# A change to a kernel

A Trainium2 kernel in raw Bass. Each change is traced through the code before it is run; then its result is given, and at the end why.

## The inputs

From the reference program:

~~~python
kernel_name = 'mk_gnn_resnorm_d4_gnn_r16_9a7dcf'
~~~

The reference program's inputs, by name, type and shape:

~~~text
x: float32 [6250, 128]
src: int32 [100000]
dst: int32 [100000]
edge_attr_128: float32 [100000, 128]
edge_weight: float32 [100000]
L0_gnn_W1: float32 [128, 64]
L0_gnn_b1: float32 [64]
L0_gnn_W2: float32 [64, 128]
L0_gnn_b2: float32 [128]
L1_gnn_W: float32 [128, 128]
L1_gnn_b: float32 [128]
L2_gnn_enc_W: float32 [128, 128]
L2_gnn_enc_b: float32 [128]
L2_gnn_W1: float32 [5, 128, 256]
L2_gnn_b1: float32 [5, 256]
L2_gnn_bn1_g: float32 [5, 256]
L2_gnn_bn1_b: float32 [5, 256]
L2_gnn_W2: float32 [5, 256, 128]
L2_gnn_b2: float32 [5, 128]
L2_gnn_bn_g: float32 [5, 128]
L2_gnn_bn_b: float32 [5, 128]
L3_gnn_Wq1: float32 [128, 128]
L3_gnn_bq1: float32 [128]
L3_gnn_Wk1: float32 [128, 128]
L3_gnn_bk1: float32 [128]
L3_gnn_Wv1: float32 [128, 128]
L3_gnn_bv1: float32 [128]
L3_gnn_We1: float32 [1, 128]
L3_gnn_Ws1: float32 [128, 128]
L3_gnn_bs1: float32 [128]
L3_gnn_Wq2: float32 [128, 128]
L3_gnn_bq2: float32 [128]
L3_gnn_Wk2: float32 [128, 128]
L3_gnn_bk2: float32 [128]
L3_gnn_Wv2: float32 [128, 128]
L3_gnn_bv2: float32 [128]
L3_gnn_We2: float32 [1, 128]
L3_gnn_Ws2: float32 [128, 128]
L3_gnn_bs2: float32 [128]
~~~

## The kernel

This version passes the check below. Parts that the changes do not touch are left out, as marked.

~~~python
import concourse.bass as bass
import concourse.mybir as mybir
from contextlib import ExitStack
F32 = mybir.dt.float32
I32 = mybir.dt.int32
BF16 = mybir.dt.bfloat16
I16 = mybir.dt.int16
U8 = mybir.dt.uint8
ALU = mybir.AluOpType
ACT = mybir.ActivationFunctionType
AX = mybir.AxisListType
P = 128
N, E, D, HID = 6250, 100000, 128, 64
LAYERS, HEADS, HEAD = 5, 4, 32
EDGE_TILES = -(-E // P)
NODE_TILES = -(-N // P)
WINDOWS = NODE_TILES + 1
COLS = WINDOWS * P
GROUP = 4
RING = 4
PAIRS = -(-(EDGE_TILES + NODE_TILES - 1) // (GROUP * RING)) * GROUP * RING
GROUPS = PAIRS // GROUP
ROUNDS = GROUPS // RING
KBLOCKS = -(-(PAIRS + 2 * GROUP) // P)
KCOLS = KBLOCKS * P
CHUNK = 400
CHUNKS = COLS // CHUNK
FULL = N // CHUNK
LOT = 16
SHEAVES = 24
CANDIDATES = E // (LOT * P)
SPAN = 256
MARCH = LOT + NODE_TILES - 1
LEGS = 8
LEG = MARCH // LEGS
HELD = 4
# ... lines 37 to 42 stand in the diff
PLACES = (0, 1, 3, 4, 5, 7)
PER = len(PLACES)
BODY = 2 * PER
LEAD = LOOSE - SHEAVES * PER
QUEUE = SHEAVES * LOT
QBLOCKS = QUEUE // P
assert CANDIDATES - (N - 1) // SPAN >= SHEAVES and SHEAVES % 2 == 0 and QUEUE % P == 0
assert LEAD >= DRAWS - 1 and BODY % DRAWS == 0 and BODY % DEEP == 0 and LCOLS >= (LOOSE + 2) * BUNCH
assert MARCH == LEGS * LEG and LEGS == 8 and LOT == 2 * LEG and HELD == 4
assert (DRAWS + 2 * DEEP) * BUNCH <= 3 * RING * GROUP
BLOCK_STEP = 3 * HID * 2
TILE_STEP = P * 4
UNIT = 8
# ... lines 56 to 60 left out
assert 2 * LEAD == (NODE_TILES + 1) // TURN
# ... lines 62 to 68 left out
assert sum(SPANS) == GROUPS and all(b == a + FRESH for a, b in zip(SPANS, SPANS[1:]))
# ... lines 70 to 75 left out
        self.sem = ctx.enter_context(nc.semaphore(name))
        self.base = credit
        self.credit = credit
    def at(self, n):
        return self.base + n
    def passed(self, n):
        self.base += n
class Ctx:
    pass
def _setup(ctx, nc):
# ... lines 86 to 101 left out
    c.gbuf, c.ebuf, c.sel = (
# ... lines 103 to 105 left out
    c.idx = sb("idx", [P, RING, GROUP], I32)
    c.pick = sb("pick", [P, DRAWS, BUNCH], I32)
    c.pairs = sb("pairs", [P, 3 * KCOLS])
    c.srcK = c.pairs[:, 0:KCOLS].bitcast(I32)
# ... lines 110 to 114 left out
    c.srcL = c.pairs[:, 0:LCOLS].bitcast(I32)
# ... lines 116 to 143 left out
    def gate(name, credit=CREDIT):
# ... lines 145 to 147 left out
    c.index = gate("index")
    c.select = gate("select")
    c.joined = gate("joined")
    c.message = gate("message")
    c.product = gate("product")
# ... lines 153 to 165 left out
    c.tick_act = gate("tick_act")
    c.tick_dve = gate("tick_dve")
    c.tick_pool = gate("tick_pool")
# ... lines 169 to 197 left out
    c.fetched = [gate(f"fetched{i}", 0) for i in range(SHELVES)]
    c.stowed = [gate(f"stowed{i}", 0) for i in range(SHELVES)]
    c.drawing = [gate(f"drawing{i}", 0) for i in range(DRAWS)]
    c.sheaf = [gate(f"sheaf{i}", 0) for i in range(2)]
    c.row = [gate(f"row{i}", 0) for i in range(4)]
    c.gathered = [gate(f"gathered{i}", 0) for i in range(RING)]
# ... lines 204 to 206 left out
    c.spilled = [gate(f"spilled{i}", 0) for i in range(RING)]
# ... lines 208 to 215 left out
def _hold(eng, gate, n, tick=None):
    v = gate.at(n)
    eng.wait_ge(gate.sem, v)
    if tick is not None and not isinstance(v, int):
        eng.sem_inc(tick.sem, 1)
def _loop(eng, first, end):
    return eng.bass.Fori(first, end, engines=[eng.engine], hint_back_edge=True, head_slot={eng.engine: 0})
# ... lines 223 to 269 left out
def _walk(c, ins, dram):
# ... lines 271 to 365 left out
    with nc.psum_tensor("hidden_ps", [P, 4, 512], F32) as hidden_ps, nc.Block() as block:
        @block.tensor
        def _(e):
            e.wait_ge(c.stored[0].sem, c.stored[0].at(0))
            e.wait_ge(c.stored[1].sem, c.stored[1].at(0))
            for k in range(CHUNKS):
                e.wait_ge(c.chunked.sem, c.chunked.at(k - 3))
                e.matmul(hidden_ps[0:HID, k % 4, 0:CHUNK], c.W1g[:, :], c.A[:, k * CHUNK:(k + 1) * CHUNK],
                         start=True, stop=True).then_inc(c.product.sem, 1)
        @block.scalar
        def _(e):
            for k in range(CHUNKS):
                e.wait_ge(c.product.sem, c.product.at(k + 1))
                e.copy(c.E[0:HID, k * CHUNK:(k + 1) * CHUNK], hidden_ps[0:HID, k % 4, 0:CHUNK]
                       ).then_inc(c.chunked.sem, 1)
        @block.sync
        def _(e):
            for g in c.stored + c.spilled:
# ... lines 384 to 389 left out
            e.dma_start(c.nRow[:, :], dram.n.rearrange("(a x) -> a x", a=1)).then_inc(c.moved.sem, 16)
            e.wait_ge(c.moved.sem, c.moved.at(64))
        @block.gpsimd
        def _(e):
            tiles = c.idx[:, :, :].rearrange("p a b -> p (a b)")
            _small(c, e, c.small_pool, 1, lambda: e.tensor_copy(tiles[:, 0:KBLOCKS], edge_i))
# ... lines 396 to 401 stand in the diff
            for t in range(3):
                c.gathered[t].passed(16 * KBLOCKS)
                e.wait_ge(c.gathered[t].sem, c.gathered[t].at(0))
    c.moved.passed(64)
    c.product.passed(CHUNKS)
    c.chunked.passed(CHUNKS)
    size = P * KBLOCKS
    short = c.B[:, 4096:4096 + size // 2].bitcast(I16)
    with nc.psum_tensor("rel_ps", [P, 1024], F32) as rel_ps, nc.psum_tensor("src_ps", [P, 1024], F32) as src_ps, \
# ... lines 411 to 425 left out
        with nc.Block() as block:
# ... lines 427 to 441 left out
            def _(e):
                e.wait_ge(c.small_pe.sem, c.small_pe.at(1))
                e.tensor_copy(c.relK[:, :], rel_ps[:, 0:KCOLS])
                e.tensor_copy(c.srcK[:, :], src_ps[:, 0:KCOLS])
# ... lines 446 to 459 left out
def _lots(c, ins, dram, attr, sorted_attr):
    nc = c.nc
    B, C, R = c.B, c.C[:, :], c.rings
# ... lines 463 to 465 left out
    begin, span, good, before, base, mine = (B[:, 1280 + 64 * i:1280 + 64 * i + n] for i in range(6))
    begin, span, good, before, base = (t[:, 0:CANDIDATES] for t in (begin, span, good, before, base))
# ... lines 468 to 496 left out
    pick = c.F[:, 3968:4096].bitcast(BF16)
# ... lines 498 to 536 left out
    with counting, nc.psum_tensor(c.name("ends"), [P, 512], F32) as ps, nc.psum_tensor(c.name("count"), [P, 512], F32) as count_ps, \
            nc.psum_tensor(c.name("spread"), [P, 2, 512], F32) as spread_ps, nc.Block() as block_:
        @block_.tensor
        def _(e):
# ... lines 541 to 550 left out
            last.then_inc(c.product.sem, 1)
# ... lines 552 to 561 left out
        def _(e):
# ... lines 563 to 566 left out
            e.copy(flipped[:, 0:4 * P], flip_ps[:, 0, :]).then_inc(c.chunked.sem, 1)
            e.copy(flipped[:, 4 * P:KCOLS], flip_ps[:, 1, 0:KCOLS - 4 * P]).then_inc(c.chunked.sem, 1)
            e.wait_ge(c.product.sem, c.product.at(1))
            e.copy(degrees[0:NODE_TILES, :], hist[0:NODE_TILES, 0, 0:P]).then_inc(c.chunked.sem, 1)
# ... lines 571 to 573 left out
        def _(e):
# ... lines 575 to 605 left out
            step(lambda: e.tensor_tensor(cube(g1, QBLOCKS, CANDIDATES), deep(before, QBLOCKS, CANDIDATES),
# ... lines 607 to 611 left out
            step(lambda: e.tensor_tensor(cube(g1, SHEAVES, CANDIDATES), deep(before, SHEAVES, CANDIDATES),
# ... lines 613 to 641 left out
    for g in (c.turned, c.product, c.rooted):
        g.passed(1)
    with nc.Block() as block_:
# ... lines 645 to 658 left out
                        ).then_inc(c.loaded.sem, 16)
            e.wait_ge(c.moved.sem, c.moved.at(64))
        @block_.gpsimd
        def _(e):
            tiles = c.idx[:, :, :].rearrange("p a b -> p (a b)")
            _small(c, e, c.small_pool, 1, lambda: e.tensor_copy(tiles[:, 0:LBLOCKS], edge_i))
# ... lines 665 to 670 stand in the diff
            for t in range(2):
                c.gathered[t].passed(16 * blocks)
                e.wait_ge(c.gathered[t].sem, c.gathered[t].at(0))
        @block_.vector
        def _(e):
            D = c.D
# ... lines 677 to 685 left out
    size = LBLOCKS * P
    with nc.psum_tensor(c.name("rel"), [P, 4, 512], F32) as ps:
        with nc.Block() as block_:
            @block_.vector
            def _(e):
# ... lines 691 to 702 left out
                e.tensor_copy(c.srcL, ps[:, 1, :])
# ... lines 704 to 732 left out
    shelves = _shelves(C, 2048, UNIT, 4)
# ... lines 734 to 738 left out
    with nc.psum_tensor(c.name("ranks"), [P, 4, 512], F32) as ps, \
# ... lines 740 to 820 left out
        def _(e):
            e.iota(far_s, [[0, per], [P, steps]], base=P, channel_multiplier=0, allow_small_or_imprecise_dtypes=True
                   ).then_inc(c.joined.sem, 1)
            e.iota(lane, [[LOT, per], [0, steps]], base=0, channel_multiplier=0, allow_small_or_imprecise_dtypes=True
                   ).then_inc(c.joined.sem, 1)
# ... lines 826 to 837 left out
    top, into, gate, by_p = (B[:, 1280 + i * 1152:1280 + i * 1152 + SHEAVES * steps] for i in range(4))
# ... lines 839 to 842 left out
    shelves = _shelves(D, 1024, UNIT, 4)
# ... lines 844 to 849 left out
    with nc.psum_tensor(c.name("first"), [P, 512], F32) as first_ps, \
# ... lines 851 to 876 left out
        def _(e):
# ... lines 878 to 888 left out
            e.wait_ge(c.joined.sem, c.joined.at(2))
# ... lines 890 to 916 left out
        def _(e):
            _stow(c, e, AHEAD * UNIT, BESIDE, shelves)
# ... lines 919 to 922 left out
    _stowed(c, BESIDE, shelves)
    c.moved.passed(16)
    c.joined.passed(2)
    c.told.passed(4)
    c.small_pe.passed(4)
def _shelves(t, at, size, count):
    return [t[:, at + k * size * D:at + (k + 1) * size * D].rearrange("p (a x) -> p a x", x=D) for k in range(count)]
def _fetch(c, e, first, k, shelves):
    b, use = k % len(shelves), k // len(shelves)
    size = shelves[b].shape[1]
    if use > 0:
# ... lines 934 to 939 stand in the diff
    for k in range(count):
        b, use = k % len(shelves), k // len(shelves)
        size = shelves[b].shape[1]
        at = first + k * size
        e.wait_ge(c.fetched[b].sem, c.fetched[b].at(16 * size * (use + 1)))
        e.dma_start(c.sorted_attr[at // LOT, :, at % LOT:at % LOT + size, :], shelves[b]).then_inc(c.stowed[b].sem, 16)
    for b in range(min(len(shelves), count)):
        e.wait_ge(c.stowed[b].sem, c.stowed[b].at(16 * len(range(b, count, len(shelves)))))
def _stowed(c, count, shelves):
    for b, shelf in enumerate(shelves):
        uses = len(range(b, count, len(shelves)))
        c.fetched[b].passed(16 * shelf.shape[1] * uses)
        c.stowed[b].passed(16 * uses)
class Fill:
    def __init__(self, c, count, shelves):
        self.c, self.count, self.shelves = c, count, shelves
        self.first = c.filled
        c.filled += count * FILL
    def fetch(self, e):
        for k in range(self.count):
            _fetch(self.c, e, self.first, k, self.shelves)
    def stow(self, e):
        _stow(self.c, e, self.first, self.count, self.shelves)
    def done(self):
        _stowed(self.c, self.count, self.shelves)
def _bunch(nc, eng, row, q, top, why, groups=1):
    return nc.values_load_multi_w_load_instructions(
        row[0:1, bass.ds(q * BUNCH, groups * BUNCH)], engines=[eng.engine], min_val=0, max_val=top,
        skip_runtime_bounds_check_because=why)[1]
def _words_one(nc, eng, row, k):
    return nc.values_load_multi_w_load_instructions(
        row[0:1, bass.ds(k, 1)], engines=[eng.engine], min_val=0, max_val=COLS - SPAN,
        skip_runtime_bounds_check_because="clamped when it was made")[1][0]
def _words(nc, eng, row, q, top, why, groups=1):
    return nc.values_load_multi_w_load_instructions(
        row[0:1, bass.ds(q * GROUP, groups * GROUP)], engines=[eng.engine], min_val=0, max_val=top,
# ... lines 976 to 978 left out
def _converse(c, table, query, agg, odd, score, spill, dram, x, skip, offset, spare, weights=()):
    nc = c.nc
    cell = D + 2 * HEADS
    size = RING * GROUP * 2 * D
    most = SPANS[-1] * GROUP * HEADS
    room = c.DE[:, WINDOWS * cell:2 * COLS]
    gbuf = room[:, 0:size].rearrange("p (a b x) -> p a b x", a=RING, b=GROUP)
# ... lines 986 to 991 left out
    value, turn = (c.gbuf[:, 2 * i:2 * i + 2, :, :] for i in range(2))
# ... lines 993 to 1015 left out
        at = PAIRS * HEADS + most + 4
        return c.F[:, at:at + seq(k) + 1]
    def run(k):
        at = PAIRS * HEADS + 2 * most + 5
# ... lines 1020 to 1030 left out
    with nc.psum_tensor(c.name("part"), [P, 2, GROUP, 2 * P], F32) as part, \
# ... lines 1032 to 1036 left out
        def _(e):
            def store(i, g):
                e.wait_ge(c.gathered[g].sem, c.gathered[g].at(16 * GROUP * (i + 1)))
                e.dma_start(spill[bass.ds(i * RING + g, 1), :, :, :].rearrange("a p r f -> (a p) r f"),
                            gbuf[:, g, :, D:2 * D]).then_inc(c.spilled[g].sem, 16)
            def load(i, g):
                q = i * RING + g
                e.wait_ge(c.blended.sem, c.blended.at(q - 1))
                e.dma_start(value[:, g % 2, :, :], spill[bass.ds(q, 1), :, :, :].rearrange("a p r f -> (a p) r f")
# ... lines 1046 to 1054 left out
            with _loop(e, *rounds(0)) as i:
                for g in range(RING):
                    store(i, g)
            for k in range(1, last + 1):
# ... lines 1059 to 1063 left out
                for g in range(RING):
                    e.wait_ge(c.spilled[g].sem, c.spilled[g].at(16 * begin))
                with _loop(e, begin + FRESH // RING, end) as i:
# ... lines 1067 to 1069 left out
            for g in range(RING):
                e.wait_ge(c.spilled[g].sem, c.spilled[g].at(16 * ROUNDS))
            e.wait_ge(c.blended.sem, c.blended.at(STARTS[last]))
            e.wait_ge(c.product.sem, c.product.at(GROUPS))
            for g in range(RING):
                e.dma_start(c.gbuf[:, g, :, :], spill[STARTS[last] + g, :, :, :]).then_inc(c.attrs[g].sem, 16)
            if weights:
# ... lines 1077 to 1089 stand in the diff
        def _(e):
            def index(i, g):
                q = i * RING + g
                _hold(e, c.joined, q - RING + 1, c.tick_act)
                e.wait_ge(c.spilled[g].sem, c.spilled[g].at(16 * i))
                e.copy(c.idx[:, g, :], c.srcK[:, bass.ds(q * GROUP, GROUP)]).then_inc(c.index.sem, 1)
            def select(q, g):
                e.wait_ge(c.product.sem, c.product.at(q - RING + 1))
                for r in range(GROUP):
                    e.activation(c.sel[:, g, r, :], c.iota[:, :], ACT.Abs,
                                 bias=c.relK[:, bass.ds(q * GROUP + r, 1)], scale=-1.0).then_inc(c.near.sem, 1)
                e.wait_ge(c.near.sem, c.near.at((q + 1) * GROUP))
                e.activation(c.sel[:, g, :, :], c.sel[:, g, :, :], ACT.Relu, bias=c.ones[:, 0:1], scale=-1.0
                             ).then_inc(c.select.sem, 1)
            def look(i, g):
                q = i * RING + g
                _hold(e, c.product, q - 1, c.tick_act)
                e.wait_ge(c.turned.sem, c.turned.at(q + 1))
                e.activation(turn[:, g % 2, :, :], turned[:, g % 2, :, :], ACT.Copy).then_inc(c.message.sem, 1)
                index(i + (g + 2) // RING, (g + 2) % RING)
                select(q + 2, (g + 2) % RING)
            def draw(q, g):
                e.wait_ge(c.scattered.sem, c.scattered.at(2 * (q - RING + 1)))
                for r in range(GROUP):
                    e.activation(marks[:, g, r, :], c.iota[:, :], ACT.Abs,
                                 bias=c.relK[:, bass.ds(q * GROUP + r, 1)], scale=-1.0).then_inc(c.close.sem, 1)
                e.wait_ge(c.close.sem, c.close.at((q + 2) * (GROUP // 2)))
                e.activation(marks[:, g, :, :], marks[:, g, :, :], ACT.Relu, bias=c.ones[:, 0:1], scale=-1.0
                             ).then_inc(c.drawn.sem, 1)
            def extend(k, q, g):
                e.wait_ge(c.scattered.sem, c.scattered.at(2 * (q - 1)))
                e.copy(msg[:, g % 2, :, D:D + HEADS], lot(score, q)).then_inc(c.expanded.sem, 1)
                e.copy(msg[:, g % 2, :, D + HEADS:cell], lot(told(k), q - STARTS[k])).then_inc(c.expanded.sem, 1)
            def soft_part(k, n):
                if n == 0:
                    e.wait_ge(c.lined.sem, c.lined.at(step(k, 5)))
                    e.copy(alpha(k), soft[:, 0:seq(k)]).then_inc(c.lined.sem, 1)
                if n == 5:
# ... lines 1128 to 1130 left out
                    for h in range(HEADS):
                        e.copy(by_row(scores(k), k)[:, :, h, :],
                               soft[:, 0:seq(k)].rearrange("p (j h c) -> p j h c", h=HEADS, c=SEQ_ROWS)[:, :, h, :]
                               ).then_inc(c.lined.sem, 1)
                if n == 7 and k > 0:
                    e.wait_ge(c.lined.sem, c.lined.at(step(k, 49)))
                    e.activation(factor[:, 0:HEADS], fall, ACT.Exp, scale=HEAD ** -0.5).then_inc(c.lined.sem, 1)
            def skipped(chunks):
                for n in chunks:
                    e.wait_ge(c.applied.sem, c.applied.at(n + 1))
                    e.activation(skip[:, n * CHUNK:(n + 1) * CHUNK], skips[:, n % 4, 0:CHUNK], ACT.Identity,
                                 bias=offset).then_inc(c.chunked.sem, 1)
            for q in range(2):
                index(0, q)
            select(0, 0)
            select(1, 1)
            with _loop(e, *rounds(0)) as i:
                for g in range(RING):
                    look(i, g)
            for k in range(1, last + 1):
                begin, end = rounds(k)
                for n in range(FRESH):
                    look(begin + n // RING, n % RING)
                    soft_part(k - 1, n)
                if k == 1:
                    draw(0, 0)
                def steps(i, final):
                    for g in range(RING):
# ... lines 1159 to 1162 left out
                        if g % 2 == 0:
                            draw(q + 2, (g + 2) % RING)
                e.wait_ge(c.lined.sem, c.lined.at(step(k, 0)))
                extend(k - 1, STARTS[k - 1], 0)
                with _loop(e, begin + FRESH // RING, end - 1) as i:
# ... lines 1168 to 1175 left out
        def _(e):
            def turned_to(i, g):
                q = i * RING + g
                _hold(e, c.select, q + 1, c.tick_pe)
# ... lines 1180 to 1183 left out
            def ask(i, g):
# ... lines 1185 to 1188 left out
                for r in range(GROUP):
                    done = e.matmul(part[:, g % 2, r, 0:D + HEADS], turn[:, g % 2, r, :],
                                    query[:, bass.ds(where[r] * (D + HEADS), D + HEADS)], start=True, stop=True)
                done.then_inc(c.product.sem, 1)
# ... lines 1193 to 1255 left out
            e.wait_ge(c.joined.sem, c.joined.at(GROUPS))
# ... lines 1257 to 1263 left out
        def _(e):
            def tell(q, b):
                weight = c.wK[:, bass.ds(q * GROUP, GROUP)].unsqueeze(2).to_broadcast([P, GROUP, HEADS])
                e.wait_ge(c.product.sem, c.product.at(q + 1))
                e.tensor_tensor(edge[:, b, :].rearrange("p (r h) -> p r h", h=HEADS),
                                part[:, b, :, D:D + HEADS], weight, ALU.mult).then_inc(c.keyed.sem, 1)
            def multiply(i, g):
                e.wait_ge(c.gathered[g].sem, c.gathered[g].at(16 * GROUP * (i + 1)))
# ... lines 1272 to 1277 left out
            def finish(q, b):
                e.wait_ge(c.keyed.sem, c.keyed.at(2 * q + 2))
                e.tensor_tensor(score[:, bass.ds(q * GROUP * HEADS, GROUP * HEADS)], bare[:, b, :],
                                edge[:, b, :], ALU.add).then_inc(c.joined.sem, 1)
# ... lines 1282 to 1308 left out
            def soft_part(k, n):
# ... lines 1310 to 1314 left out
                if n == 0:
                    e.wait_ge(c.joined.sem, c.joined.at(STARTS[k] + SPANS[k]))
                    done(0)
                    if k == last:
                        for g in range(RING):
                            e.wait_ge(c.spilled[g].sem, c.spilled[g].at(16 * ROUNDS))
# ... lines 1321 to 1380 left out
                if n == 7 and k > 0:
# ... lines 1382 to 1403 left out
                    cells = wins[:, bass.ds(where, 1), :].rearrange("p a x -> p (a x)")
# ... lines 1405 to 1414 left out
            with _loop(e, *rounds(0)) as i:
# ... lines 1416 to 1418 left out
            for k in range(1, last + 1):
# ... lines 1420 to 1445 left out
                with _loop(e, begin + FRESH // RING, end - 1) as i:
                    steps(i, False)
                steps(end - 1, True)
            for n in range(FRESH):
                soft_part(last, n)
    for gate in (c.product, c.joined, c.message, c.scored):
        gate.passed(GROUPS)
    c.turned.passed(GROUPS + 1)
    c.keyed.passed(2 * GROUPS)
    c.select.passed(GROUPS + 2)
    c.near.passed((GROUPS + 2) * GROUP)
    c.index.passed(GROUPS + 2)
    for g in c.gathered:
        g.passed(16 * GROUP * ROUNDS)
    for g in c.spilled:
        g.passed(16 * ROUNDS)
    early = STARTS[last]
    for g in c.attrs:
        g.passed(16 * early // RING)
    c.blended.passed(early)
    for gate in (c.scattered, c.expanded):
        gate.passed(2 * early)
    c.added.passed(early * GROUP)
    for gate in (c.drawn, c.marked):
# ... lines 1470 to 1477 left out
def _attend(c, agg, odd, score, told, spill, weights=()):
# ... lines 1479 to 1484 left out
    gbuf, marks = c.gbuf, c.ebuf
    msg = c.DE[:, WINDOWS * cell:WINDOWS * cell + RING * GROUP * cell].rearrange(
        "p (a b x) -> p a b x", a=RING, b=GROUP)
    def lot(x, q):
        return x[:, bass.ds(q * GROUP * HEADS, GROUP * HEADS)].rearrange("p (r h) -> p r h", h=HEADS)
    with nc.psum_tensor(c.name("part"), [P, RING, GROUP, 2 * P], F32) as part, nc.Block() as block:
        @block.sync
        def _(e):
            _load(c, e, weights)
            with _loop(e, 1, rounds) as i:
                for g in range(RING):
                    q = i * RING + g
                    _hold(e, c.scored, q - RING + 1, c.tick_sp)
                    e.dma_start(gbuf[:, g, :, :], spill[bass.ds(q + first, 1), :, :, :].rearrange(
# ... lines 1499 to 1502 left out
        def _(e):
            def heads(x, g):
                return x[:, g, :, 0:D].rearrange("p r (h x) -> p r h x", h=HEADS)
            with _loop(e, 0, rounds) as i:
                for g in range(RING):
                    q = i * RING + g
                    _hold(e, c.product, q - RING + 1, c.tick_pool)
                    _hold(e, c.attrs[g], 16 * (i + 1), c.tick_pool)
                    e.tensor_tensor(heads(msg, g), heads(gbuf, g),
# ... lines 1512 to 1514 left out
        def _(e):
            def draw(m, g):
                q = m * 2
                _hold(e, c.product, q - RING + 1, c.tick_act)
                for r in range(GROUP):
                    e.activation(marks[:, g, r, :], c.iota[:, :], ACT.Abs,
                                 bias=c.relK[:, bass.ds((q + first) * GROUP + r, 1)], scale=-1.0).then_inc(c.near.sem, 1)
                _hold(e, c.near, m * GROUP, c.tick_act)
                e.activation(marks[:, g, :, :], marks[:, g, :, :], ACT.Relu, bias=c.ones[:, 0:1], scale=-1.0
                             ).then_inc(c.drawn.sem, 1)
            def extend(q, g):
                _hold(e, c.product, q - RING + 1, c.tick_act)
                e.copy(msg[:, g, :, D:D + HEADS], lot(score, q + first)).then_inc(c.expanded.sem, 1)
                e.copy(msg[:, g, :, D + HEADS:cell], lot(told, q)).then_inc(c.expanded.sem, 1)
# ... lines 1529 to 1539 left out
        def _(e):
            with _loop(e, 0, rounds) as i:
                for g in range(RING):
# ... lines 1543 to 1553 left out
                    last.then_inc(c.product.sem, 1)
        @block.vector
        def _(e):
            def select(m, g):
# ... lines 1558 to 1587 left out
def _room(c, spare, width):
    r = Ctx()
    cell = 3 * width // 2
    table = c.DEF[:, COLS:COLS + NODE_TILES * cell].bitcast(BF16)
    left = c.DEF[:, COLS + NODE_TILES * cell:COLS + (2 * COLS if width == D else COLS)]
    size, msg = TURN * width, LOT * width
    r.table = table
# ... lines 1595 to 1606 left out
    tile, at = BUNCH * P, DRAWS * BUNCH * P
    r.gbuf = c.rings[:, 0:DRAWS * BUNCH * width].rearrange("p (a b x) -> p a b x", a=DRAWS, b=BUNCH)
# ... lines 1609 to 1612 left out
def _mixed(c, kind, table, agg, width, dram, room, begin=None, attr=None, weights=(), fresh=False, fill=None):
    nc = c.nc
    edge = kind == "edge"
    gbuf, ebuf, sel, shelves, batch = room.gbuf, room.ebuf, room.sel, len(room.stage), GROUP
# ... lines 1617 to 1622 left out
    def q_of(i, n):
        return i * BODY + (LEAD + n)
    def real(i, n):
        return not isinstance(i, int) or q_of(i, n) < LOOSE
    def uses(i, n, ring):
        return (i * (BODY // ring) + ((LEAD + n) // ring + 1)) * (16 * BUNCH)
    def draw(n):
        return (LEAD + n) % DRAWS
# ... lines 1631 to 1664 left out
    with ExitStack() as ctx:
# ... lines 1666 to 1673 left out
        def _(e):
            def load_row(t):
                e.wait_ge(c.low.sem, c.low.at(t + 1 - shelves))
                count = min(TURN, NODE_TILES - t * TURN)
                e.dma_start(staged(t), rows[t:t + 1, :, 0:count, :].rearrange("a p t f -> (a p) t f")
                            ).then_inc(c.row[t % shelves].sem, 16)
# ... lines 1680 to 1690 left out
            def load_hots(i, h, k):
                _hold(e, c.spent, legs(i, h, k) + (1 - HELD), c.tick_sp)
                e.dma_start(room.hots[:, k % HELD, :],
                            dram.hots[bass.ds(i * 2 + h, 1), k, :, :].rearrange("a p x -> (a p) x")
                            ).then_inc(c.hotload[k % HELD].sem, 16)
            def load_near(i, h, k):
                _hold(e, c.hot, (legs(i, h, k) - 1) * 2, c.tick_sp)
                e.dma_start(room.near[k % 2], dram.steps.rearrange("(q a) x -> q (a x)", a=LEG)[
                    bass.ds(legs(i, h, k), 1), :].to_broadcast([P, LEG * P])).then_inc(c.steps[k % 2].sem, 16)
            def keep_hots(i, h, k):
                _hold(e, c.hot, (legs(i, h, k) + 1) * 2, c.tick_sp)
                e.dma_start(dram.hots[bass.ds(i * 2 + h, 1), k, :, :].rearrange("a p x -> (a p) x"),
# ... lines 1703 to 1710 left out
            def half(i, h):
                for m in range(PER):
                    n = h * PER + m
                    if edge and real(i, n + DEEP):
# ... lines 1715 to 1720 left out
            if edge:
                for n in range(2):
                    load_attr(0, n - LEAD)
            for t in range(shelves):
                load_row(t)
            if edge:
                for n in range(2, DEEP):
                    load_attr(0, n - LEAD)
# ... lines 1729 to 1731 left out
            for n in range(-LEAD, 0):
                for t in (2 * (n + LEAD), 2 * (n + LEAD) + 1):
                    if t + shelves < STEPS:
                        load_row(t + shelves)
# ... lines 1736 to 1741 left out
            with _loop(e, 1, final) as i:
# ... lines 1743 to 1746 left out
            if fresh:
                for g in c.hotload:
                    e.wait_ge(g.sem, g.at(16 * SHEAVES * LEGS // HELD))
            if fill:
                fill.stow(e)
            if weights:
# ... lines 1753 to 1761 stand in the diff
            for n in range(-LEAD, 0):
                fetch(0, n)
            with _loop(e, 0, rounds) as i:
                for n in range(BODY):
                    fetch(i, n)
            if fill:
                fill.fetch(e)
        @block.scalar
        def _(e):
            def index(i, n):
                _hold(e, c.product, q_of(i, n) - DRAWS + 1, c.tick_act)
                e.copy(c.pick[:, draw(n), :], c.srcL[:, bass.ds(q_of(i, n) * BUNCH, BUNCH)]).then_inc(c.index.sem, 1)
            def select(i, n):
                q = q_of(i, n)
                to = sel[:, deep(n), :, :]
                _hold(e, c.product, q - DEEP + 1, c.tick_act)
                for r in range(BUNCH):
                    e.activation(to[:, r, :], c.iota[:, :], ACT.Abs, bias=c.relL[:, bass.ds(q * BUNCH + r, 1)],
                                 scale=-1.0).then_inc(c.near.sem, 1)
                e.wait_ge(c.near.sem, c.near.at(q * BUNCH + BUNCH))
                e.activation(to, to, ACT.Relu, bias=c.ones[:, 0:1], scale=-1.0).then_inc(c.select.sem, 1)
            def relu(i, n):
                x = gbuf[:, draw(n), :, :]
                e.wait_ge(c.joined.sem, c.joined.at(q_of(i, n) + 1))
                e.activation(x, x, ACT.Relu).then_inc(c.message.sem, 1)
            def clean(i, h, b):
                x = room.msg[h][:, b * batch:(b + 1) * batch, :]
                _hold(e, c.drained, lots(i, h, b) + 1, c.tick_act)
                e.activation(x, x, ACT.Relu).then_inc(c.cleaned.sem, 1)
            def high(t):
                e.wait_ge(c.row[t % shelves].sem, c.row[t % shelves].at(16 * (t // shelves + 1)))
                e.copy(piece(t)[:, :, 0, :], staged(t)).then_inc(c.high.sem, 1)
            def middle(t):
                _hold(e, c.rest, t + 1, c.tick_act)
                e.copy(piece(t)[:, :, 1, :], staged(t)).then_inc(c.middle.sem, 1)
            def ahead(i, n):
                if real(i, n + DRAWS - 1):
                    index(i, n + DRAWS - 1)
                if real(i, n + DEEP - 1):
                    select(i, n + DEEP - 1)
            def half(i, h):
                for m in range(PER):
                    n = h * PER + m
                    if edge:
                        relu(i, n)
                    ahead(i, n)
                    if edge and m < 3 and exists(*earlier(i, h)):
                        for b in ((0, 1), (2,), (3,))[m]:
                            clean(*earlier(i, h), b)
            for n in range(-LEAD, DRAWS - 1 - LEAD):
                index(0, n)
            for n in range(-LEAD, DEEP - 1 - LEAD):
                select(0, n)
            for n in range(-LEAD, 0):
                for t in (2 * (n + LEAD), 2 * (n + LEAD) + 1):
                    high(t)
                    if t > 0:
                        middle(t - 1)
                if n == -1:
                    middle(STEPS - 1)
# ... lines 1822 to 1826 left out
            with _loop(e, 1, final) as i:
# ... lines 1828 to 1835 left out
        def _(e):
            def scatter(i, n):
                q = q_of(i, n)
                _hold(e, c.select, q + 1, c.tick_pe)
                _hold(e, c.added, (q - 1) * BUNCH, c.tick_pe)
                if edge:
                    _hold(e, c.message, q + 1, c.tick_pe)
                else:
                    _hold(e, c.drawing[draw(n)], uses(i, n, DRAWS), c.tick_pe)
                for r in range(BUNCH):
                    last = e.matmul(part[0:width, (LEAD + n) % 2, r, :], gbuf[:, draw(n), r, 0:width],
                                    sel[:, deep(n), r, :], start=True, stop=True)
                last.then_inc(c.product.sem, 1)
# ... lines 1849 to 1857 left out
            def leg(i, h, k, hop):
# ... lines 1859 to 1862 left out
                for m in range(LEG):
# ... lines 1864 to 1869 left out
                    for j in (2, 1, 0):
                        if x < LOT:
                            terms = room.cells[:, bass.ds(place(hop[m], j), 2 * width)].bitcast(BF16)
                            to = wide[:, x * P:x * P + width]
                        else:
                            at = ((x - LOT + 1) * 3 + j) * width
                            terms = room.table[:, at:at + width]
# ... lines 1877 to 1925 left out
        def _(e):
            def join(i, n):
# ... lines 1928 to 1930 left out
                e.tensor_tensor(x, x, ebuf[:, deep(n), :, :], ALU.add).then_inc(c.joined.sem, 1)
# ... lines 1932 to 1940 left out
            def mark(i, h, b):
                _hold(e, c.struck, lots(i, h, b) - 1, c.tick_dve)
                for a in range(b * batch, (b + 1) * batch):
                    e.tensor_scalar(room.marks[:, a % 8, :], c.wide_iota[:, :],
                                    c.relS[:, bass.ds(tiles(i, h, a), 1)], None, ALU.is_equal).then_inc(c.marked.sem, 1)
# ... lines 1946 to 1971 left out
            def adds(i, n, where):
                q = q_of(i, n)
                _hold(e, c.product, q + 1, c.tick_dve)
                for r in range(BUNCH):
                    into = wins[0:width, bass.ds(where[r], 1), :].rearrange("p a x -> p (a x)")
                    e.wait_ge(c.added.sem, c.added.at(q * BUNCH + r))
                    e.tensor_tensor(into, into, part[0:width, (LEAD + n) % 2, r, :], ALU.add).then_inc(c.added.sem, 1)
            def places(i, n, count):
                return _bunch(nc, e, c.nLoose, q_of(i, n), WINDOWS - 1, "it counts node tiles", count)
            def half(i, h):
                for m in range(PER):
                    n = h * PER + m
                    if edge and real(i, n + 2):
# ... lines 1985 to 1991 left out
                    if m == 2 and exists(*older(i, h)):
                        sum_up(*older(i, h), q_of(i, n) * BUNCH)
                    adds(i, n, where[m % 2 * BUNCH:(m % 2 + 1) * BUNCH])
# ... lines 1995 to 2003 left out
            if edge:
                for n in range(2):
                    join(0, n - LEAD)
            for n in range(-LEAD, 0):
                for t in (2 * (n + LEAD), 2 * (n + LEAD) + 1):
# ... lines 2009 to 2020 left out
            with _loop(e, 1, final) as i:
# ... lines 2022 to 2024 left out
                half(final, h)
            mark(final, 0, batches - 1)
            sum_up(final, 0, LOOSE * BUNCH)
            for b in range(batches):
                mark(final, 1, b)
            sum_up(final, 1, LOOSE * BUNCH)
    if fill:
        fill.done()
    for gate in (c.product, c.select, c.index):
        gate.passed(LOOSE)
    c.added.passed(LOOSE * BUNCH)
    c.near.passed(LOOSE * BUNCH)
    c.cleared.passed(1)
    for g in range(DRAWS):
        c.drawing[g].passed(16 * BUNCH * len(range(g, LOOSE, DRAWS)))
    if edge:
        for g in range(DEEP):
            c.attrs[g].passed(16 * BUNCH * len(range(g, LOOSE, DEEP)))
    if edge:
        c.joined.passed(LOOSE)
        c.message.passed(LOOSE)
# ... lines 2046 to 2059 left out
    for b in range(shelves):
        c.row[b].passed(16 * len(range(b, STEPS, shelves)))
    for g in (c.high, c.rest, c.middle, c.low):
        g.passed(STEPS)
def _chunk(i, size=CHUNK):
    return bass.ds(i * size, size)
# ... lines 2066 to 2069 left out
def _dense(c, parts, by="act", prepare=None, fore=None, feed=None, batch=None, fill=None):
# ... lines 2071 to 2089 left out
    with nc.psum_tensor(c.name("dense"), [P, banks, k, 512], F32) as ps, nc.Block() as block:
        if fore:
            @block.gpsimd
            def _(e):
                x, a, b, op = fore
                for n in range(CHUNKS):
                    at = slice(n * CHUNK, (n + 1) * CHUNK)
                    e.tensor_tensor(x[:, at], a[:, at], b[:, at], op).then_inc(c.joined.sem, 1)
# ... lines 2098 to 2138 left out
        def _(e):
            with e.Fori(0, rounds) as i:
                for b in range(banks):
# ... lines 2142 to 2151 left out
                    last.then_inc(c.product.sem, 1)
        if feed or batch or by == "dve":
            @block.vector
            def _(e):
# ... lines 2156 to 2161 left out
                def steps(e, n, b, left):
# ... lines 2163 to 2166 left out
                    if batch:
                        _hold(e, c.chunked, (n + 1) * k, c.tick_dve)
                        for o, (_, out, _, _, _) in enumerate(parts):
                            real = out[:, n * CHUNK:N] if isinstance(n, int) and n == FULL else out[:, _chunk(n)]
                            e.bn_stats(c.stats[:, o, bass.ds(n * 6, 6)], real).then_inc(c.varied.sem, 1)
# ... lines 2172 to 2211 left out
def _project(c, x, both, query, we, weights=()):
# ... lines 2213 to 2216 left out
    with nc.psum_tensor(c.name("project"), [P, SLOTS, 512], F32) as ps, nc.Block() as block:
        @block.scalar
        def _(e):
            def step(n, b, i):
                _hold(e, c.product, n + 1 - SLOTS, c.tick_act)
                e.copy(stage[:, b, :], x[:, _chunk(n, P)]).then_inc(c.staged.sem, 1)
            _turns(e, step, steps)
        @block.tensor
        def _(e):
            def step(n, b, i):
                _hold(e, c.staged, n + 1, c.tick_pe)
                _hold(e, c.chunked, 2 * (n + 1 - SLOTS), c.tick_pe)
                e.matmul(ps[:, b, 0:cols], stage[:, b, :], c.W3[:, 0:cols],
                         start=True, stop=True).then_inc(c.product.sem, 1)
# ... lines 2231 to 2265 left out
def _table(c, x, out, width=D, other=None, op=None, apply=None, source=None, base=None, fill=None):
    nc = c.nc
    size = TURN * P
# ... lines 2269 to 2272 left out
    with nc.psum_tensor(c.name("turn"), [P, SLOTS, 1024], F32) as ps, nc.Block() as block:
        if source:
            @block.gpsimd
            def _(e):
                for n in range(STEPS):
                    e.tensor_tensor(part(source[0], n), part(source[0], n), part(other, n), op).then_inc(c.joined.sem, 1)
# ... lines 2279 to 2313 left out
        def _(e):
            def ready(n):
# ... lines 2316 to 2318 left out
                if source:
                    e.wait_ge(c.joined.sem, c.joined.at(n + 1))
# ... lines 2321 to 2358 left out
def _norm(c, x, plus, rows, out=None, back=True, late=None, fill=None):
    nc = c.nc
    size = TURN * P
# ... lines 2362 to 2370 left out
        at = n % SLOTS * size + t * P
# ... lines 2372 to 2382 left out
    with nc.psum_tensor(c.name("turn"), [P, SLOTS, 1024], F32) as ps, nc.Block() as block:
# ... lines 2384 to 2391 left out
        def _(e):
            for n in range(0, STEPS, 1 if late else 2):
                e.tensor_tensor(part(x, n), part(x, n), part(plus, n), ALU.add).then_inc(c.joined.sem, 1)
# ... lines 2395 to 2397 left out
        def _(e):
# ... lines 2399 to 2404 left out
            for n in range(STEPS):
                if late:
                    e.wait_ge(c.joined.sem, c.joined.at(n + 1))
# ... lines 2408 to 2433 left out
        def _(e):
            def back_copy(n):
                e.wait_ge(c.fed.sem, c.fed.at(n + 1))
                e.copy(part(x, n), ps[:, n % SLOTS, 0:size]).then_inc(c.chunked.sem, 1)
            for n in range(STEPS):
# ... lines 2439 to 2441 left out
                if n > 0:
                    e.wait_ge(c.turned.sem, c.turned.at(n))
                    e.copy(part(rows, n - 1), ps[:, (n - 1) % SLOTS, 0:size]).then_inc(c.chunked.sem, 1)
            e.wait_ge(c.turned.sem, c.turned.at(STEPS))
            e.copy(part(rows, STEPS - 1), ps[:, (STEPS - 1) % SLOTS, 0:size]).then_inc(c.chunked.sem, 1)
# ... lines 2447 to 2460 left out
        def _(e):
            for n in range(STEPS):
# ... lines 2463 to 2466 left out
                else:
                    e.wait_ge(c.joined.sem, c.joined.at(n // 2 + 1))
# ... lines 2469 to 2513 left out
    size = TURN * P
# ... lines 2515 to 2561 left out
def build(nc, ins, out):
    with ExitStack() as ctx:
# ... lines 2564 to 2582 left out
        A, B, C, D_, E_, F = c.A[:, :], c.B, c.C[:, :], c.D, c.E, c.F[:, :]
# ... lines 2584 to 2675 left out
    columns, at = [], {}
# ... lines 2677 to 2681 left out
        at[name] = (sum(b.shape[1] for b in columns), width)
# ... lines 2683 to 2692 left out
~~~

## The check

Each version is built for the chip and then run in the instruction-level simulator with its race detector on. The run must end, and the outputs must be finite and agree with the reference within bounds. A version can fail by a data race, a semaphore race, a deadlock, NaN or inf, wrong values, a read of memory that it has not written, or a refusal by the build. The simulator fills memory that was never written with NaN and refuses most reads of bytes that still belong to an earlier tile. The race detector takes semaphore waits and drains, with what follows from them, as order. Queue order serves between TensorE's matmuls and transposes, except in the row-tile case below; on another engine it does not order a compute instruction's write after an earlier compute instruction's read, whatever the distance. It also counts as data races, when nothing orders them, two engines on one PSUM bank and 32-partition quadrant, reads included; two matmuls from different row tiles of one tiling mode into one bank and quadrant; and two Pool instructions in which different Q7 cores both read or both write the same 16 partitions, the cores being counted from each operand's start partition. A wait on an engine's compute instruction covers its earlier compute instructions. Most reads of SBUF or PSUM bytes last written under another tensor's name are refused, padding included.

## Change 1, to the kernel above

~~~diff
--- before.py
+++ after.py
@@ -37,6 +37,7 @@
 BUNCH = 3
 DRAWS = 6
 DEEP = 4
+ALOFT = 2
 LOOSE = -(-(EDGE_TILES - SHEAVES * LOT + NODE_TILES - 1) // BUNCH)
 LBLOCKS = -(-LOOSE * BUNCH // P)
 LCOLS = LBLOCKS * P
@@ -396,6 +397,9 @@
             for k in range(KBLOCKS):
                 for t, (rows, src) in enumerate(((rows_d, "dst"), (rows_s, "src"), (rows_w, "w"))):
                     out = rows[:, k, :] if src == "w" else rows[:, k, :].bitcast(I32)
+                    if 3 * k + t >= ALOFT:
+                        before, done = (3 * k + t - ALOFT) % 3, (3 * k + t - ALOFT) // 3
+                        e.wait_ge(c.gathered[before].sem, c.gathered[before].at(16 * (done + 1)))
                     e.indirect_dma_start(out, None, ins[src],
                                          bass.IndirectOffsetOnAxis(ap=tiles[:, k:k + 1], axis=0)
                                          ).then_inc(c.gathered[t].sem, 16)
@@ -665,6 +669,8 @@
             _small(c, e, c.small_pool, 1, lambda: e.tensor_copy(tiles[:, LBLOCKS:blocks], whole[:, 0:QBLOCKS]))
             for k in range(blocks):
                 for t, (to, name) in enumerate(((rows_d, "dst"), (rows_s, "src"))):
+                    if k > 0:
+                        e.wait_ge(c.gathered[t].sem, c.gathered[t].at(16 * k))
                     e.indirect_dma_start(to[:, k * P:(k + 1) * P].bitcast(I32), None, ins[name],
                                          bass.IndirectOffsetOnAxis(ap=tiles[:, k:k + 1], axis=0)
                                          ).then_inc(c.gathered[t].sem, 16)
@@ -934,6 +940,12 @@
         e.wait_ge(c.stowed[b].sem, c.stowed[b].at(16 * use))
     for a in range(size):
         at = first + k * size + a
+        if a >= ALOFT:
+            e.wait_ge(c.fetched[b].sem, c.fetched[b].at(16 * (size * use + a - ALOFT + 1)))
+        elif k > 0:
+            p = (k - 1) % len(shelves)
+            e.wait_ge(c.fetched[p].sem, c.fetched[p].at(
+                16 * (size * ((k - 1) // len(shelves)) + size + a - ALOFT + 1)))
         e.indirect_dma_start(shelves[b][:, a, :], None, c.attr,
                              bass.IndirectOffsetOnAxis(ap=c.edgeS[:, at:at + 1], axis=0)).then_inc(c.fetched[b].sem, 16)
 def _stow(c, e, first, count, shelves):
@@ -1077,13 +1089,25 @@
                 e.wait_ge(c.loaded.sem, c.loaded.at(0))
         @block.gpsimd
         def _(e):
-            with _loop(e, 0, ROUNDS) as i:
+            def landed(i, g, r):
+                if g < 0:
+                    i, g = i - 1, g + RING
+                _hold(e, c.gathered[g], i * (16 * GROUP) + 16 * (r + 1), c.tick_pool)
+            def fetch(i, g):
+                _hold(e, c.index, i * RING + g + 1, c.tick_pool)
+                for r in range(GROUP):
+                    if r >= ALOFT:
+                        landed(i, g, r - ALOFT)
+                    elif not (isinstance(i, int) and g == 0):
+                        landed(i, g - 1, r - ALOFT + GROUP)
+                    e.indirect_dma_start(gbuf[:, g, r, :], None, table,
+                                         bass.IndirectOffsetOnAxis(ap=c.idx[:, g, r:r + 1], axis=0)
+                                         ).then_inc(c.gathered[g].sem, 16)
+            for g in range(RING):
+                fetch(0, g)
+            with _loop(e, 1, ROUNDS) as i:
                 for g in range(RING):
-                    _hold(e, c.index, i * RING + g + 1, c.tick_pool)
-                    for r in range(GROUP):
-                        e.indirect_dma_start(gbuf[:, g, r, :], None, table,
-                                             bass.IndirectOffsetOnAxis(ap=c.idx[:, g, r:r + 1], axis=0)
-                                             ).then_inc(c.gathered[g].sem, 16)
+                    fetch(i, g)
             e.wait_ge(c.product.sem, c.product.at(GROUPS))
             e.memset(odd, 0.0)
         @block.scalar
@@ -1753,9 +1777,15 @@
                 e.wait_ge(c.loaded.sem, c.loaded.at(0))
         @block.gpsimd
         def _(e):
+            def landed(i, n, r):
+                _hold(e, c.drawing[draw(n)], uses(i, n, DRAWS) - 16 * (BUNCH - 1 - r), c.tick_pool)
             def fetch(i, n):
                 _hold(e, c.index, q_of(i, n) + 1, c.tick_pool)
                 for r in range(BUNCH):
+                    if r >= ALOFT:
+                        landed(i, n, r - ALOFT)
+                    elif n > -LEAD:
+                        landed(i, n - 1, r - ALOFT + BUNCH)
                     e.indirect_dma_start(gbuf[:, draw(n), r, 0:width], None, table,
                                          bass.IndirectOffsetOnAxis(ap=c.pick[:, draw(n), r:r + 1], axis=0)
                                          ).then_inc(c.drawing[draw(n)].sem, 16)
~~~

### Trace

1. The diff, hunk by hunk.
 - Constant: `ALOFT = 2`.
 - `_walk`, gpsimd: a wait on `c.gathered[before]` before each gather from the third on; three semaphores, used in rotation.
 - `_lots`, gpsimd: for `k > 0`, a wait on `c.gathered[t]` at `16 * k`; two semaphores.
 - `_fetch`: waits on `c.fetched[b]` or on the previous shelf's `c.fetched[p]` before each indirect DMA into a shelf.
 - `_converse`, gpsimd: round 0 is peeled, `landed` waits on `c.gathered[g]`, ticks on `c.tick_pool`; `gbuf` and `c.idx` as before.
 - `_mixed`, gpsimd: `landed` waits on `c.drawing[draw(n)]`, ticks on `c.tick_pool`.
 No buffer, PSUM bank or shape changes.

2. `_walk`. Number the gathers d = 3k + t. d = 0 and 1 go out freely. d = 2 waits on `gathered[0]` at 16, and only d = 0 has been issued there. d = 3 (k=1, t=0) waits on `gathered[1]` at 16; d = 1 alone is issued there. d = 4 waits on `gathered[2]` at 16, from d = 2. In general the wait for d-2 falls on semaphore (d-2)%3, whose next user is d+1, not yet issued. For KBLOCKS: EDGE_TILES = 782, NODE_TILES = 49, 830/16 rounds up to 52, PAIRS = 832, KBLOCKS = ceil(840/128) = 7, so d ends at 20, waiting on `gathered[0]` at 112 for d = 18. Each wait asks for the whole count issued on its semaphore, so only the full set of increments meets it. This hunk closes.

3. `_lots`. Before gather (k, t), exactly k gathers have been issued on `gathered[t]`, and the wait asks for 16k. k=1: 16; k=2: 32. One gather per semaphore is in flight. The target is again the complete count. The final wait after `passed(16 * blocks)` is unchanged. This closes as well.

4. `_fetch`, first trip: k = 0, b = 0, use = 0, size = UNIT = 8. a = 0 and a = 1 issue with no wait, both `.then_inc(c.fetched[b].sem, 16)` on `fetched[0]`. At a = 2 the line is `e.wait_ge(c.fetched[b].sem, c.fetched[b].at(16 * (size * use + a - ALOFT + 1)))`, which is base + 16*(0+2-2+1) = base + 16. Two DMAs worth 32 are outstanding on that same semaphore. Question: can only DMA 0 meet base + 16?

5. Answer from the engine: both are SWDGE gathers from Pool. The Trainium skill's DMA page says the sixteen SDMA engines finish independently and nothing orders DMAs across them. It also says that two DMAs in flight sharing one semaphore let a wait for the first DMA's count pass early, because the second's increments fill it. Nothing between a = 0 and a = 1 waits, so DMA 1's increments may arrive before DMA 0's are complete. Base + 16 can be met by DMA 0, by DMA 1, or by a mix. That is a wait that different increments can meet.

6. Does a later shape repair it? a = 3 waits for base + 32, with three issued (48): DMA 0 is not proved landed either, so any two of 0, 1, 2 may meet it. a = 7 waits for 96 with 112 issued. For k = 1, a = 0, p = 0: 16*(0 + 8 + 0 - 2 + 1) = 112, with 128 issued, partial again; a = 1 asks for 128, the whole, and is sound. So seven of the eight targets are partial once k > 0.

7. Is the data harmed by it? `_stow` waits for `16 * size * (use + 1)`, the full total, and reuse of a shelf waits on `stowed[b]`. The bytes therefore stay ordered; the early pass only loosens the throttle. The defect lies in the semaphore wait, not in the shelf contents, so a data race does not follow from this hunk.

8. `_converse`, round 0. g = 0: r = 0, 1 skip the wait because `isinstance(i, int) and g == 0`. r = 2: `landed(0, 0, 0)` asks `gathered[0]` for 16 with r = 0 and r = 1 issued, total 32. r = 3 asks for 32 with 48 issued. g = 1, r = 0: `landed(0, 0, 2)` asks for 48 with 64 issued; r = 1 asks for 64, complete. Loop i = 1, g = 0, r = 0: g-1 = -1 becomes i = 0, g = 3, target 48 on `gathered[3]`, 64 issued. Middle i = 26, g = 2, r = 2: 26*64 + 16 with 26*64 + 32 issued. Last i = 51: same shape. The indexing is exact, but three of the four targets are partial, with two unordered DMAs able to meet each.

9. Can the peel or the new waits hang? Each `landed` waits only on gathers that precede it in the Pool stream and were already issued, and `index` for q = 0, 1 comes before the loop with later ones from `look`. No new cycle appears. Totals on `gathered` remain 64*52, matching `g.passed(16 * GROUP * ROUNDS)`. The extra `tick_pool` increments come from symbolic targets; the accounting of ticks is not judged.

10. `_mixed`. `uses(i, n, DRAWS)` is the full slot count after draw n. r = 2: `landed(i, n, 0)` asks uses - 32, with r = 0 and 1 of that bunch issued (uses - 16): partial. r = 0 for n > -LEAD: previous slot at uses - 16, all three issued: partial. r = 1: previous slot at uses, complete. n = 0 in the loop uses n-1 = -1, giving q = 12i + LEAD - 1 and `(LEAD - 1) // 6 + 1`, the right slot and count. No deadlock; the same ambiguity.

11. Are the consumers' waits disturbed? `store`, `multiply` and `scatter` still wait for full counts and their slots are reused only behind `joined` and `spilled`, or `product`. Names resolve: `RING`, `GROUP`, `draw`, `uses` are in scope. Instruction operands are unchanged, so legality and first writes are untouched.

12. Weighing: hunks 2 and 3 keep one DMA per semaphore in flight; the `_fetch`, `_converse` and `_mixed` hunks wait on intermediate counts of a semaphore that two unordered DMAs raise. This is present on every schedule's first trips, at the first `a = 2` or `r = 2` wait reached. Data order, counts and liveness hold. The forecast is a semaphore race, the remaining doubt being whether the detector takes one Pool queue's completions as ordered.

Verdict before the run: it fails with a semaphore race (chance of passing: 27 in 100).

### Result

The version failed with a semaphore race.

~~~text
SemaphoreRace: Pool (I-3254) waits for semaphore $154 fetched0 >= 16, which can be met by Pool (I-3248) (incremented it to 16) and also by Pool (I-3251) (incremented it to 32): on hardware the wait may pass after either.
~~~

## Why change 1 failed

Another version passed the same check. Against the failing version (the hunks that bear on the fault; 10 others are left out):

~~~diff
--- before.py
+++ after.py
@@ -940,12 +934,6 @@
         e.wait_ge(c.stowed[b].sem, c.stowed[b].at(16 * use))
     for a in range(size):
         at = first + k * size + a
-        if a >= ALOFT:
-            e.wait_ge(c.fetched[b].sem, c.fetched[b].at(16 * (size * use + a - ALOFT + 1)))
-        elif k > 0:
-            p = (k - 1) % len(shelves)
-            e.wait_ge(c.fetched[p].sem, c.fetched[p].at(
-                16 * (size * ((k - 1) // len(shelves)) + size + a - ALOFT + 1)))
         e.indirect_dma_start(shelves[b][:, a, :], None, c.attr,
                              bass.IndirectOffsetOnAxis(ap=c.edgeS[:, at:at + 1], axis=0)).then_inc(c.fetched[b].sem, 16)
 def _stow(c, e, first, count, shelves):
@@ -1089,34 +1077,24 @@
                 e.wait_ge(c.loaded.sem, c.loaded.at(0))
         @block.gpsimd
         def _(e):
-            def landed(i, g, r):
-                if g < 0:
-                    i, g = i - 1, g + RING
-                _hold(e, c.gathered[g], i * (16 * GROUP) + 16 * (r + 1), c.tick_pool)
-            def fetch(i, g):
-                _hold(e, c.index, i * RING + g + 1, c.tick_pool)
-                for r in range(GROUP):
-                    if r >= ALOFT:
-                        landed(i, g, r - ALOFT)
-                    elif not (isinstance(i, int) and g == 0):
-                        landed(i, g - 1, r - ALOFT + GROUP)
-                    e.indirect_dma_start(gbuf[:, g, r, :], None, table,
-                                         bass.IndirectOffsetOnAxis(ap=c.idx[:, g, r:r + 1], axis=0)
-                                         ).then_inc(c.gathered[g].sem, 16)
-            for g in range(RING):
-                fetch(0, g)
-            with _loop(e, 1, ROUNDS) as i:
+            def index(i, g):
+                q = i * RING + g
+                _hold(e, c.joined, q - RING + 1, c.tick_pool)
+                _hold(e, c.spilled[g], 16 * i, c.tick_pool)
+                e.tensor_copy(c.idx[:, g, :], c.srcK[:, bass.ds(q * GROUP, GROUP)]).then_inc(c.index.sem, 1)
+            index(0, 0)
+            with _loop(e, 0, ROUNDS) as i:
                 for g in range(RING):
-                    fetch(i, g)
+                    _hold(e, c.index, i * RING + g + 1, c.tick_pool)
+                    for r in range(GROUP):
+                        e.indirect_dma_start(gbuf[:, g, r, :], None, table,
+                                             bass.IndirectOffsetOnAxis(ap=c.idx[:, g, r:r + 1], axis=0)
+                                             ).then_inc(c.gathered[g].sem, 16)
+                    index(i + (g + 1) // RING, (g + 1) % RING)
             e.wait_ge(c.product.sem, c.product.at(GROUPS))
             e.memset(odd, 0.0)
         @block.scalar
         def _(e):
-            def index(i, g):
-                q = i * RING + g
-                _hold(e, c.joined, q - RING + 1, c.tick_act)
-                e.wait_ge(c.spilled[g].sem, c.spilled[g].at(16 * i))
-                e.copy(c.idx[:, g, :], c.srcK[:, bass.ds(q * GROUP, GROUP)]).then_inc(c.index.sem, 1)
             def select(q, g):
                 e.wait_ge(c.product.sem, c.product.at(q - RING + 1))
                 for r in range(GROUP):
@@ -1777,18 +1752,18 @@
                 e.wait_ge(c.loaded.sem, c.loaded.at(0))
         @block.gpsimd
         def _(e):
-            def landed(i, n, r):
-                _hold(e, c.drawing[draw(n)], uses(i, n, DRAWS) - 16 * (BUNCH - 1 - r), c.tick_pool)
+            def index(i, n):
+                _hold(e, c.product, q_of(i, n) - DRAWS + 1, c.tick_pool)
+                e.tensor_copy(c.pick[:, draw(n), :], c.srcL[:, bass.ds(q_of(i, n) * BUNCH, BUNCH)]
+                              ).then_inc(c.index.sem, 1)
             def fetch(i, n):
                 _hold(e, c.index, q_of(i, n) + 1, c.tick_pool)
                 for r in range(BUNCH):
-                    if r >= ALOFT:
-                        landed(i, n, r - ALOFT)
-                    elif n > -LEAD:
-                        landed(i, n - 1, r - ALOFT + BUNCH)
                     e.indirect_dma_start(gbuf[:, draw(n), r, 0:width], None, table,
                                          bass.IndirectOffsetOnAxis(ap=c.pick[:, draw(n), r:r + 1], axis=0)
                                          ).then_inc(c.drawing[draw(n)].sem, 16)
+                index(i, n + 1)
+            index(0, -LEAD)
             for n in range(-LEAD, 0):
                 fetch(0, n)
             with _loop(e, 0, rounds) as i:
~~~

The message names the `_fetch` wait. With k = 0, `fetched[0]` starts from credit 0. The gathers a = 0 and a = 1 are issued with no wait, and each raises it by 16. At a = 2, `e.wait_ge(c.fetched[b].sem, c.fetched[b].at(16 * (size * use + a - ALOFT + 1)))` asks for 16 while 32 is already issued. I-3248 and I-3251 match those two gathers, and I-3254 the wait; either can meet it.

The deciding rule is in the message, and the Trainium skill's DMA page supports it: the SDMA engines finish independently, so with two DMAs in flight on one semaphore, the later one's increments can fill the earlier one's count.

Removing the waits in `_fetch` cures this, because only full totals remain: `_stow` asks for `16 * size * (use + 1)`, as the original kernel did. The like partial waits in `_converse` and `_mixed` go too; whether they would be reported was not run. The repair drops the throttle rather than building a sound one.

On a chip the wait can pass early, but the printed consumer `_stow` still waits for the full total and shelf reuse waits on `stowed`, so this early pass damages no data; only the limit on gathers in flight is loosened.

The trace in hindsight. Steps 4 and 5 decided it, by the reported cause: base + 16 with two gathers, worth 32, issued on `fetched[0]`. Step 1 is loose: it says `_fetch` waits before each indirect DMA into a shelf, but with k = 0 the first two have no wait, as step 4 says. Another slip, step 10: "giving q = 12i + LEAD - 1 and `(LEAD - 1) // 6 + 1`, the right slot and count" omits the loop term. `uses` gives 2i + (LEAD - 1) // 6 + 1, times 48; with LEAD = 149 - 144 = 5 that is 48 * (2i + 1). Its partial-wait finding stands.

The doubt in step 12, whether one Pool queue's completions count as ordered, is settled for two gathers in flight on one semaphore: the checker does not take their increments as ordered. Steps 8 and 10 name the same fault in `_converse` and `_mixed`; the message reports neither, and the passing version has neither wait. Step 9 left the tick accounting open.

To carry over. When a change adds waits to limit indirect DMAs in flight, check at each wait whether its target equals everything issued so far on that semaphore; a smaller target can be met by the wrong one, unless the increments it leaves out are ordered after those it counts.
